# A change to a kernel

A Trainium2 kernel in Tile for eight cores. Each change is traced through the code before it is run; then its result is given, and at the end why.

## The inputs

From the reference program:

~~~python
kernel_name = 'mk_audio_tower_d1_tok_audfeat512_r4_236433'
~~~

The reference program's inputs, by name, type and shape, before any split over the cores:

~~~text
x: bfloat16 [16, 64, 750]
L0_tok_w1: bfloat16 [202, 808]
L0_tok_b1: bfloat16 [808]
L0_tok_w2: bfloat16 [808, 128]
L0_tok_b2: bfloat16 [128]
L0_attn_W_qkv: bfloat16 [128, 1536]
L0_attn_W_out: bfloat16 [512, 128]
L0_attn_b_out: bfloat16 [128]
L0_ffn_Wr: bfloat16 [128, 8]
L0_ffn_W1: bfloat16 [8, 128, 512]
L0_ffn_b1: bfloat16 [8, 512]
L0_ffn_W2: bfloat16 [8, 512, 128]
L0_ffn_b2: bfloat16 [8, 128]
~~~

## The kernel

This version passes the check below.

~~~python
import math
import ml_dtypes
import numpy as np
import concourse.bass as bass
from concourse import mybir
from concourse.kernels.custom_comms.mesh import tile_mesh_allgather_device
F32 = mybir.dt.float32
F16 = mybir.dt.float16
BF = mybir.dt.bfloat16
ALU = mybir.AluOpType
AF = mybir.ActivationFunctionType
AX = mybir.AxisListType.X
GROUPS = [list(range(8))]
TINY = 1e-9
KWAYS = 16
ROUNDS = 5
WARM = 4
FAR = 0.25
PASSES = 10
BRANCHERS = [mybir.EngineType.PE, mybir.EngineType.Activation, mybir.EngineType.DVE, mybir.EngineType.Pool, mybir.EngineType.SP]
def input_shard_spec():
    return {"x": (("core_a", "core_b", "hbm"), None, None)}
def _dft_table():
    n = np.arange(200)[:, None]
    k = np.arange(101)[None, :]
    ang = 2.0 * np.pi * ((n * k) % 200) / 200.0
    c, s = np.cos(ang), -np.sin(ang)
    s[:, 0] = 0.0
    s[:, 100] = 0.0
    full = np.stack([c, s], axis=1)
    hi = full.astype(np.float16)
    lo = (full - hi.astype(np.float64)).astype(np.float16)
    t = np.stack([hi, lo], axis=1).reshape(2, 100, 2, 2, 101)
    return np.ascontiguousarray(t.transpose(1, 0, 2, 3, 4))
def kernel(tc, ins, outs):
    nc = tc.nc
    out = outs[0]
    dft_d = nc.inline_tensor(_dft_table(), name="dft_const")
    id_d = nc.inline_tensor(np.eye(128, dtype=np.float32), name="ident_const")
    sel = np.zeros((128, 4, 128), np.float16)
    for p in range(128):
        m = (p % 64) // 2
        if m < 4:
            sel[p, m, :] = -1.0
    sel_d = nc.inline_tensor(sel, name="sel_const")
    small = np.zeros((128, 64), np.float32)
    small[:, 0] = np.arange(128) % 16 + 1
    small[:, 8:24] = np.arange(128)[:, None] % 16 == np.arange(16)[None, :]
    small[:, 24] = -0.5
    small[:, 25] = TINY
    small[:, 26] = math.e
    small[:, 27] = 0.5
    small[:, 30 : 30 + ROUNDS] = 2.0 / (KWAYS + 1.0) ** np.arange(1, ROUNDS + 1)
    small[:, 28] = np.arange(128) > 0
    small[:, 29] = np.arange(128) == 0
    zero_d = nc.inline_tensor(np.zeros((1, 4096), ml_dtypes.bfloat16), name="zero_const")
    small_d = nc.inline_tensor(small, name="small_const")
    ij = np.add.outer(np.arange(9), np.arange(9)).astype(np.float32)
    ij[0, 0] = 1e-30
    rec_d = nc.inline_tensor(np.tile((1.0 / ij).reshape(1, 81), (128, 1)).astype(np.float32), name="rec_const")
    with (
        tc.sbuf_pool(name="const", bufs=1) as cst,
        tc.sbuf_pool(name="work", bufs=2) as wk,
        tc.sbuf_pool(name="one", bufs=1) as one,
        tc.psum_pool(name="ps", bufs=1) as pp,
    ):
        def ps2(shape, dtype=F32):
            return pp.tile(shape, dtype, name="pwide", tag="pwide", bufs=2)
        def psr(shape, dtype=F32):
            return pp.tile(shape, dtype, name="prow", tag="prow", bufs=2)
        def ps1(shape, dtype=F32):
            return pp.tile(shape, dtype, name="pnarrow", tag="pnarrow", bufs=2)
        nc.scalar.preload_act_table_set("natural_log_exp_and_others")
        xt = one.tile([128, 800], BF, name="xt")
        nc.sync.dma_start(out=xt[:, 0:750], in_=ins["x"][:].rearrange("b c f -> (b c) f"))
        idf = cst.tile([128, 128], F32, name="idf")
        nc.scalar.dma_start(out=idf[:], in_=id_d[:, :])
        dft = cst.tile([100, 2, 2, 2, 101], F16, name="dft")
        nc.scalar.dma_start(out=dft[:], in_=dft_d[:])
        small = cst.tile([128, 64], F32, name="small")
        nc.scalar.dma_start(out=small[:], in_=small_d[:, :])
        w1t = cst.tile([102, 2, 808], BF, name="w1t")
        w1 = ins["L0_tok_w1"]
        nc.sync.dma_start(out=w1t[0:101, 0, :], in_=w1[0:101, :])
        nc.sync.dma_start(out=w1t[0:101, 1, :], in_=w1[101:202, :])
        nc.sync.dma_start(out=w1t[101:102, 0, :], in_=ins["L0_tok_b1"][:].unsqueeze(0))
        w2t = cst.tile([102, 8, 128], BF, name="w2t")
        nc.sync.dma_start(out=w2t[0:101, :, :], in_=ins["L0_tok_w2"][:].rearrange("(m p) d -> p m d", p=101))
        nc.sync.dma_start(out=w2t[101:102, 0, :], in_=ins["L0_tok_b2"][:].unsqueeze(0))
        wqkv = cst.tile([128, 1536], BF, name="wqkv")
        nc.sync.dma_start(out=wqkv[:], in_=ins["L0_attn_W_qkv"][:, :])
        wo = cst.tile([128, 4, 128], BF, name="wo")
        nc.sync.dma_start(out=wo[:], in_=ins["L0_attn_W_out"][:].rearrange("(m p) d -> p m d", p=128))
        rec = cst.tile([128, 81], F32, name="rec")
        nc.sync.dma_start(out=rec[:], in_=rec_d[:, :])
        sel = cst.tile([128, 4, 128], F16, name="sel")
        nc.sync.dma_start(out=sel[:], in_=sel_d[:])
        bout = cst.tile([128, 128], BF, name="bout")
        nc.sync.dma_start(out=bout[:], in_=ins["L0_attn_b_out"][:].partition_broadcast(128))
        wr = cst.tile([128, 8], BF, name="wr")
        nc.sync.dma_start(out=wr[:], in_=ins["L0_ffn_Wr"][:, :])
        wr0 = cst.tile([128, 8], BF, name="wr0")
        nc.sync.dma_start(out=wr0[:], in_=ins["L0_ffn_Wr"][0, :].partition_broadcast(128))
        fw1 = cst.tile([128, 8, 512], BF, name="fw1")
        nc.sync.dma_start(out=fw1[1:128], in_=ins["L0_ffn_W1"][:, 1:128, :].rearrange("e d f -> d e f"))
        nc.sync.dma_start(out=fw1[0:1], in_=ins["L0_ffn_b1"][:].unsqueeze(0))
        g1_0 = one.tile([128, 8, 4, 256], BF, name="g1_0")
        fw0 = g1_0[:, 0:4].rearrange("p a c t -> p (a c t)").rearrange("p (e f) -> p e f", e=8)
        nc.sync.dma_start(out=fw0[1:128], in_=ins["L0_ffn_W1"][:, 0, :].partition_broadcast(127))
        nc.sync.dma_start(out=fw0[0:1], in_=zero_d[:, :].rearrange("o (e f) -> o e f", e=8))
        fw2 = cst.tile([128, 8, 4, 128], BF, name="fw2")
        nc.sync.dma_start(out=fw2[:], in_=ins["L0_ffn_W2"][:].rearrange("e (p c) d -> p e c d", c=4))
        fb2 = cst.tile([8, 128], BF, name="fb2")
        nc.sync.dma_start(out=fb2[:], in_=ins["L0_ffn_b2"][:, :])
        nc.vector.memset(xt[:, 750:800], 0.0)
        ones_h = cst.tile([128, 128], F16, name="ones_h")
        nc.vector.memset(ones_h[:], 1.0)
        warm_in = cst.tile([128, 512], F16, name="warm_in")
        nc.vector.memset(warm_in[:], 1.0)
        def keep_warm(dst, n):
            for _ in range(n):
                nc.tensor.matmul(dst, ones_h[:], warm_in[:, 0 : dst.shape[1]], start=True, stop=True)
        idb = cst.tile([128, 128], BF, name="idb")
        nc.vector.tensor_copy(idb[:], idf[:])
        idh = cst.tile([128, 128], F16, name="idh")
        nc.vector.tensor_copy(idh[:], idf[:])
        featA = one.tile([102, 512], F16, name="featA")
        nc.gpsimd.memset(featA[:], 1.0)
        featB = one.tile([101, 512], F16, name="featB")
        h1T = one.tile([102, 8, 512], F16, name="h1T")
        nc.gpsimd.memset(h1T[:, 0, :], 1.0)
        ones_f = cst.tile([128, 128], F32, name="ones_f")
        nc.gpsimd.memset(ones_f[:], 1.0)
        t16 = [one.tile([128, 128], F16, name=f"t16_{u}") for u in range(4)]
        cnd = [one.tile([128, 8, 2, 9], F32, name=f"cnd_{u}") for u in range(4)]
        rst = cst.tile([128, 16, 9], F32, name="rst")
        nc.gpsimd.memset(rst[:], 1.0)
        nc.gpsimd.memset(rst[:, :, 0:1], 0.0)
        for u in range(4):
            nc.gpsimd.memset(t16[u][:], 0.0)
            nc.gpsimd.memset(cnd[u][:, :, 0, 0:1], -1.0)
            nc.gpsimd.memset(cnd[u][:, :, 1, 0:1], 0.0)
        nc.gpsimd.tensor_scalar_mul(w1t[0:101, 1, :], w1t[0:101, 1, :], -4.0)
        def ln_stats(src):
            st = wk.tile([128, 6], F32, name="st", tag="st", bufs=4)
            mv = wk.tile([128, 2], F32, name="mv", tag="mv", bufs=4)
            nc.vector.bn_stats(st[:], src)
            nc.vector.bn_aggr(mv[:], st[:])
            rs = wk.tile([128, 1], F32, name="rs", tag="rs", bufs=4)
            nc.gpsimd.tensor_scalar_add(rs[:], mv[:, 1:2], 1e-5)
            nc.gpsimd.tensor_tensor(rs[:], rs[:], small[:, 24:25], ALU.pow)
            return src, mv, rs
        def ln_apply(ln, dstT, room=False, ps=ps1):
            src, mv, rs = ln
            xn = wk.tile([128, 128], F16, name="xn", tag="xn", bufs=3)
            nc.vector.tensor_scalar(xn[:], src, mv[:, 0:1], rs[:], ALU.subtract, ALU.mult)
            pq = ps([128, 128], F16)
            nc.tensor.transpose(pq[:], xn[:], idh[:])
            if room:
                nc.scalar.activation(dstT, pq[:], AF.Identity, bias=small[:, 29:30], scale=small[:, 28:29])
            else:
                nc.scalar.copy(dstT, pq[:])
        hres = one.tile([128, 512], F32, name="hres")
        hatt = one.tile([128, 512], F32, name="hatt")
        far = one.tile([128, 32], F32, name="far")
        taus = one.tile([128, 32], F32, name="taus")
        xnT = one.tile([128, 512], F16, name="xnT")
        x2T = one.tile([128, 512], F16, name="x2T")
        wvT = cst.tile([128, 4, 128], BF, name="wvT")
        wvo = cst.tile([128, 2, 4, 128], F16, name="wvo")
        pdft, sqs, rs_, tt, qs = [], {}, {}, {}, {}
        def square(b):
            pd = pdft[b]
            sq = wk.tile([101, 2, 256], F32, name="sq", tag="sq")
            nc.scalar.activation(sq[:], pd[:], AF.Square, bias=small[0:101, 25:26])
            ss = wk.tile([101, 256], F32, name="ss", tag="pb")
            nc.vector.scalar_tensor_tensor(ss[:], sq[:, 0, :], 1e-18, sq[:, 1, :], ALU.max, ALU.add)
            lg = wk.tile([101, 256], F32, name="lg", tag="pa")
            nc.scalar.activation(lg[:], ss[:], AF.Ln)
            r = wk.tile([101, 256], F32, name="r", tag="r")
            nc.scalar.activation(r[:], lg[:], AF.Exp, scale=0.5)
            nc.gpsimd.tensor_copy(featA[0:101, b * 256 : b * 256 + 256], r[:])
            rs_[b] = r
        def half_angle(b):
            pd = pdft[b]
            den = wk.tile([101, 256], F32, name="den", tag="pd")
            ai = wk.tile([101, 256], F32, name="ai", tag="pc")
            nc.scalar.activation(ai[:], pd[:, 1, :], AF.Abs)
            nc.vector.tensor_tensor(den[:], ai[:], rs_[b][:], ALU.add)
            ld = wk.tile([101, 256], F32, name="ld", tag="pa")
            nc.scalar.activation(ld[:], den[:], AF.Ln)
            inv = wk.tile([101, 256], F32, name="inv", tag="pb")
            nc.scalar.activation(inv[:], ld[:], AF.Exp, scale=-1.0)
            return inv
        def tangent(b, inv):
            pd = pdft[b]
            t = wk.tile([101, 256], F32, name="t", tag="pd")
            nc.vector.scalar_tensor_tensor(t[:], pd[:, 0, :], TINY, inv[:], ALU.add, ALU.mult)
            q = wk.tile([101, 256], F32, name="q", tag="pc")
            nc.vector.tensor_scalar(q[:], pd[:, 1, :], 0.0, 0.5, ALU.is_ge, ALU.subtract)
            tt[b], qs[b] = t, q
        def angle(b):
            at = wk.tile([101, 256], F32, name="at", tag="pa")
            nc.scalar.activation(at[:], tt[b][:], AF.Arctan)
            nc.vector.scalar_tensor_tensor(featB[:, b * 256 : b * 256 + 256], at[:], math.pi / 4, qs[b][:], ALU.subtract, ALU.mult)
        def hidden(b, mh):
            cs = slice(b * 256, (b + 1) * 256)
            ph = ps2([101, 4, 256])
            for mm in range(4):
                ms = slice((mh * 4 + mm) * 101, (mh * 4 + mm + 1) * 101)
                nc.tensor.matmul(ph[:, mm, :], w1t[0:102, 0, ms], featA[:, cs], start=True, stop=False)
                nc.tensor.matmul(ph[:, mm, :], w1t[0:101, 1, ms], featB[:, cs], start=False, stop=True)
            nc.scalar.activation(h1T[0:101, mh * 4 : mh * 4 + 4, cs], ph[:], AF.Gelu)
        def embed(b):
            p2 = ps1([128, 2, 128])
            for t in range(2):
                ts_ = slice(b * 256 + t * 128, b * 256 + t * 128 + 128)
                for m in range(8):
                    k = 102 if m == 0 else 101
                    nc.tensor.matmul(p2[:, t, :], h1T[0:k, m, ts_], w2t[0:k, m, :], start=(m == 0), stop=(m == 7))
            return p2
        def norm1_stats(b, p2):
            lns = [ln_stats(p2[:, t, :]) for t in range(2)]
            nc.vector.tensor_tensor(
                hres[:, b * 256 : b * 256 + 256].rearrange("p (t d) -> p t d", t=2), p2[:],
                bout[:].unsqueeze(1).to_broadcast([128, 2, 128]), ALU.add)
            return lns
        def norm1(b, lns):
            for t in range(2):
                ln_apply(lns[t], xnT[:, b * 256 + t * 128 : b * 256 + t * 128 + 128], ps=psr)
        with tc.manual_schedule(engines={mybir.EngineType.PE, mybir.EngineType.DVE}):
            keep_warm(psr([128, 64])[:], 40)
            pt = ps1([100, 2, 4, 128], BF)
            for s in range(4):
                for kc in range(2):
                    nc.tensor.transpose(pt[:, kc, s, :], xt[:, s * 200 + kc * 100 : s * 200 + kc * 100 + 100], idb[:])
            xT = one.tile([100, 2, 2, 2, 64, 2], BF, name="xT")
            for b in range(2):
                for sh in range(2):
                    src = pt[:, :, 2 * sh : 2 * sh + 2, b * 64 : (b + 1) * 64]
                    dst = xT[:, :, b, :, :, sh]
                    if sh == 0:
                        nc.vector.tensor_copy(dst, src)
                    else:
                        nc.scalar.copy(dst, src)
            keep_warm(psr([128, 512])[:], 3)
            for b in range(2):
                pd = ps1([101, 2, 256])
                rhs = xT[:, :, b].rearrange("p k a c d -> p k (a c d)")
                for ri in range(2):
                    for i in range(4):
                        kc, hl = i // 2, i % 2
                        nc.tensor.matmul(pd[:, ri, :], dft[:, kc, hl, ri, :], rhs[:, kc, :], start=(i == 0), stop=(i == 3))
                pdft.append(pd)
            square(0)
            square(1)
            invs = [half_angle(0), half_angle(1)]
            keep_warm(psr([128, 512])[:], 9)
            pw = psr([128, 4, 128], BF)
            for m in range(4):
                nc.tensor.transpose(pw[:, m, :], wqkv[:, 1024 + m * 128 : 1152 + m * 128], idb[:])
            tangent(0, invs[0])
            nc.vector.tensor_copy(wvT[:], pw[:])
            tangent(1, invs[1])
            keep_warm(psr([128, 512])[:], 7)
            pv = ps2([128, 2, 4, 128])
            for m in range(4):
                for hf in range(2):
                    sl = slice(hf * 64, hf * 64 + 64)
                    nc.tensor.matmul(pv[:, hf, m, :], wvT[sl, m, :], wo[sl, m, :], start=True, stop=True)
            nc.vector.tensor_copy(wvo[:, 0], pv[:, 0])
            keep_warm(psr([128, 512])[:], 4)
            angle(0)
            angle(1)
            nc.vector.tensor_copy(wvo[:, 1], pv[:, 1])
            hidden(0, 0)
            hidden(0, 1)
            hidden(1, 0)
            hidden(1, 1)
            p2 = [embed(0), embed(1)]
            stats1 = [norm1_stats(b, p2[b]) for b in range(2)]
            norm1(0, stats1[0])
        w1u = cst.tile([128, 8, 512], F16, name="w1u")
        def fold(*es):
            for e in es:
                nc.gpsimd.tensor_tensor(w1u[:, e, :], fw1[:, e, :], fw0[:, e, :], ALU.subtract)
        ways_h = cst.tile([128, KWAYS], F16, name="ways_h")
        wrd = cst.tile([128, 8], F16, name="wrd")
        wrr = cst.tile([128, 128], F16, name="wrr")
        bnd = cst.tile([128, 1], F32, name="bnd")
        lgx = one.tile([128, 514], F32, name="lgx")
        def router_prep():
            nc.vector.tensor_copy(ways_h[:], small[:, 8 : 8 + KWAYS])
            nc.vector.tensor_tensor(wrd[:], wr[:], wr0[:], ALU.subtract)
            nc.vector.tensor_copy(wrr[:].rearrange("p (e k) -> p e k", k=16), wrd[:].unsqueeze(2).to_broadcast([128, 8, 16]))
            wsq = cst.tile([128, 8], F32, name="wsq")
            nc.vector.tensor_tensor(wsq[:], wr[:], wr[:], ALU.mult)
            wsr = cst.tile([128, 128], F32, name="wsr")
            nc.vector.tensor_copy(wsr[:].rearrange("p (e k) -> p e k", k=16), wsq[:].unsqueeze(2).to_broadcast([128, 8, 16]))
            return wsr
        def router_bound(wsr):
            pn = ps1([128, 1])
            nc.tensor.matmul(pn[:], wsr[:], ones_f[:, 0:1], start=True, stop=True)
            nc.vector.tensor_scalar(bnd[:], pn[:], 128.0 * 1.02, 1e-12, ALU.mult, ALU.add)
            nc.gpsimd.tensor_tensor(lgx[:, 512:513], bnd[:], small[:, 27:28], ALU.pow)
            nc.gpsimd.tensor_scalar_mul(lgx[:, 513:514], lgx[:, 512:513], -1.0)
        qT = one.tile([128, 4, 512], F16, name="qT")
        kT = one.tile([128, 4, 512], F16, name="kT")
        vp = one.tile([128, 2, 2, 8, 128], F16, name="vp")
        def att_qk(b):
            pq, pk = ps2([128, 4, 256]), ps2([128, 4, 256])
            for mp in range(2):
                for w0, p in ((0, pq), (512, pk)):
                    for m in (2 * mp, 2 * mp + 1):
                        nc.tensor.matmul(p[:, m, :], wqkv[:, w0 + m * 128 : w0 + m * 128 + 128], xnT[:, b * 256 : b * 256 + 256], start=True, stop=True)
            return pq, pk
        def att_qk_copy(b, pqk, k_engine):
            for mp in range(2):
                ms, cs = slice(2 * mp, 2 * mp + 2), slice(b * 256, b * 256 + 256)
                nc.scalar.mul(qT[:, ms, cs], pqk[0][:, ms], 0.125)
                if k_engine == "v":
                    nc.vector.tensor_copy(kT[:, ms, cs], pqk[1][:, ms])
                else:
                    nc.scalar.copy(kT[:, ms, cs], pqk[1][:, ms])
        def att_v(b):
            for t in range(2):
                pv = ps2([128, 8, 128])
                for hh in range(2):
                    nc.tensor.matmul(
                        pv[:, hh * 4 : hh * 4 + 4, :].rearrange("p a d -> p (a d)"),
                        xnT[:, b * 256 + t * 128 : b * 256 + t * 128 + 128],
                        wvo[:, hh].rearrange("p a d -> p (a d)"),
                        start=True, stop=True,
                    )
                nc.scalar.copy(vp[:, b, t], pv[:])
        class Unit:
            def __init__(self, u):
                self.u, self.b = u, u // 2
                self.c, self.t16 = cnd[u], t16[u]
                self.q, self.k = qT, kT
                self.pz = {}
            def cols(self):
                return self.queries()
            def keys(self, jt):
                return slice(self.b * 256 + jt * 128, self.b * 256 + jt * 128 + 128)
            def queries(self):
                return slice(self.u * 128, self.u * 128 + 128)
            def rows(self, r):
                mp, hf = r // 2, r % 2
                sl = slice(hf * 64, hf * 64 + 64)
                pz = psr([128, 2, 256])
                for mm in range(2):
                    m = mp * 2 + mm
                    nc.tensor.matmul(pz[:, mm, :], qT[sl, m, self.u * 128 : self.u * 128 + 128], kT[sl, m, self.b * 256 : self.b * 256 + 256], start=True, stop=True)
                self.pz[r] = pz
            def tops(self, r):
                mp, hf = r // 2, r % 2
                for mm in range(2):
                    g = hf * 4 + mp * 2 + mm
                    for a in range(2):
                        nc.vector.max(self.c[:, g, a, 1:9], self.pz[r][:, mm, a * 128 : a * 128 + 128])
            def cands(self):
                cum = wk.tile([128, 8, 2, 9], F32, name="cum", tag="cum")
                nc.vector.tensor_tensor_scan(
                    cum[:].rearrange("p g a i -> p (g a i)"), rst[:].rearrange("p g i -> p (g i)"),
                    self.c[:].rearrange("p g a i -> p (g a i)"), 0.0, ALU.mult, ALU.add)
                self.cb = wk.tile([128, 8, 81], F32, name="cb", tag="cb")
                cb4 = self.cb[:].rearrange("p g (i j) -> p g i j", j=9)
                nc.gpsimd.tensor_tensor(
                    cb4, cum[:, :, 0, :].unsqueeze(3).to_broadcast([128, 8, 9, 9]),
                    cum[:, :, 1, :].unsqueeze(2).to_broadcast([128, 8, 9, 9]), ALU.add)
                nc.gpsimd.tensor_tensor(self.cb[:], self.cb[:], rec[:].unsqueeze(1).to_broadcast([128, 8, 81]), ALU.mult)
            def start(self):
                self.tau = taus[:, self.u * 8 : self.u * 8 + 8]
                nc.vector.reduce_max(self.tau, self.cb[:], AX)
            def tau_rows(self, warm=0):
                self.tau_copy()
                self.tau_turn(warm)
            def tau_copy(self):
                view = self.t16[:].rearrange("p (h m l) -> p h m l", h=2, l=2)
                tv = self.tau.rearrange("p (h m) -> p h m", h=2)
                nc.vector.tensor_copy(view[:, :, 0:4, 0], tv)
                nc.vector.tensor_tensor(view[:, :, 0:4, 1], tv, view[:, :, 0:4, 0], ALU.subtract)
            def tau_turn(self, warm=0):
                ptau = ps1([128, 512])
                keep_warm(ptau[:, 128:512], warm)
                nc.tensor.matmul(ptau[:, 0:128], self.t16[:], idh[:], start=True, stop=True)
                self.tT = wk.tile([128, 128], F16, name="tT", tag="tT", bufs=4)
                nc.scalar.copy(self.tT[:], ptau[:, 0:128])
            def relu_pass(self, engines):
                self.aT = wk.tile([128, 2, 8, 128], F16, name="aT", tag="aT", bufs=3)
                for jt in range(2):
                    pz = ps2([128, 2, 4, 128])
                    for m in range(4):
                        for hf in range(2):
                            sl = slice(hf * 64, hf * 64 + 64)
                            nc.tensor.matmul(pz[:, hf, m, :], sel[sl, m, :], self.tT[sl, :], start=True, stop=False)
                        for hf in range(2):
                            sl = slice(hf * 64, hf * 64 + 64)
                            nc.tensor.matmul(pz[:, hf, m, :], self.k[sl, m, self.keys(jt)], self.q[sl, m, self.cols()], start=False, stop=True)
                    src = pz[:].rearrange("p h m i -> p (h m) i")
                    if engines[jt] == "a":
                        nc.scalar.activation(self.aT[:, jt], src, AF.Relu)
                    else:
                        nc.vector.tensor_scalar_max(self.aT[:, jt], src, 0.0)
            def marks(self):
                self.mk = wk.tile([128, 2, 8, 128], F16, name="mk", tag="mk")
                for jt in range(2):
                    nc.vector.tensor_single_scalar(self.mk[:, jt], self.aT[:, jt], 0.0, ALU.is_gt)
            def sums(self):
                self.psk = ps1([128, 2, 8])
                for w, src in ((0, self.aT), (1, self.mk)):
                    for g in range(8):
                        for jt in range(2):
                            nc.tensor.matmul(self.psk[:, w, g : g + 1], src[:, jt, g, :], ones_h[:, 0:1], start=(jt == 0), stop=(jt == 1))
            def newton(self, check=False):
                rk = wk.tile([128, 8], F32, name="rk", tag="rk")
                nc.vector.tensor_scalar_max(rk[:], self.psk[:, 1, :], 1.0)
                nc.vector.reciprocal(rk[:], rk[:])
                dl = wk.tile([128, 8], F32, name="dl", tag="dl")
                nc.vector.scalar_tensor_tensor(dl[:], self.psk[:, 0, :], -1.0, rk[:], ALU.add, ALU.mult)
                nc.vector.tensor_tensor(self.tau, self.tau, dl[:], ALU.add)
                if check:
                    nc.gpsimd.tensor_scalar_mul(rk[:], rk[:], FAR)
                    nc.gpsimd.tensor_tensor(far[:, self.u * 8 : self.u * 8 + 8], dl[:], rk[:], ALU.subtract)
            def values(self):
                self.po = ps1([128, 128])
                n = 0
                for jt in range(2):
                    for g in range(8):
                        nc.tensor.matmul(self.po[:], self.aT[:, jt, g, :], vp[:, self.b, jt, g, :], start=(n == 0), stop=(n == 15))
                        n += 1
            def norm(self):
                h = hatt[:, self.queries()]
                nc.vector.tensor_tensor(h, self.po[:], hres[:, self.queries()], ALU.add)
                self.ln = ln_stats(h)
            def finish(self):
                ln_apply(self.ln, x2T[:, self.queries()], True)
        class AnyUnit(Unit):
            def __init__(self, b, t):
                self.b, self.t, self.t16 = b, t, t16[0]
                self.tau = taus[:, bass.ds(b * 16 + t * 8, 8)]
                self.q = wk.tile([128, 4, 128], F16, name="qs", tag="qs")
                self.k = wk.tile([128, 4, 256], F16, name="ks", tag="ks")
                nc.scalar.copy(self.q[:], qT[:, :, self.queries()])
                nc.vector.tensor_copy(self.k[:], kT[:, :, bass.ds(b * 256, 256)])
            def keys(self, jt):
                return slice(jt * 128, jt * 128 + 128)
            def cols(self):
                return slice(0, 128)
            def queries(self):
                return bass.ds(self.b * 256 + self.t * 128, 128)
            def values(self):
                self.po = ps1([128, 128])
                for n in range(16):
                    jt, g = n // 8, n % 8
                    v = vp[:, bass.ds(self.b, 1), jt, g, :].rearrange("p o d -> p (o d)")
                    nc.tensor.matmul(self.po[:], self.aT[:, jt, g, :], v, start=(n == 0), stop=(n == 15))
        un = [Unit(u) for u in range(4)]
        ysb = one.tile([128, 8, 4, 128], BF, name="ysb")
        fw1v = w1u[:].rearrange("d e (p c) -> d e p c", c=4)
        g1 = [g1_0, {}]
        EARLY_UP, EARLY_DOWN = 4, 2
        def ffn_up(b, e):
            pf = ps2([128, 4, 256])
            for fc in range(4):
                nc.tensor.matmul(pf[:, fc, :], fw1v[:, e, :, fc], x2T[:, b * 256 : b * 256 + 256], start=True, stop=True)
            if b:
                g1[1][e] = wk.tile([128, 4, 256], BF, name="g1_1", tag="g1_1", bufs=5)
                dst = g1[1][e][:]
            else:
                dst = g1[0][:, e]
            nc.scalar.activation(dst, pf[:], AF.Gelu)
        def ffn_down(b, e, engine="a"):
            rest = ffn_down_begin(b, e)
            rest(engine)
        def ffn_down_begin(b, e):
            g = g1[1][e][:] if b else g1[0][:, e]
            py = psr([128, 2, 128])
            def token_tile(t):
                for fc in range(4):
                    nc.tensor.matmul(py[:, t, :], g[:, fc, t * 128 : t * 128 + 128], fw2[:, e, fc, :], start=(fc == 0), stop=(fc == 3))
            def rest(engine):
                token_tile(1)
                if engine:
                    down_copy(b, e, py, engine)
                return py
            token_tile(0)
            return rest
        def down_copy(b, e, py, engine):
            if engine == "a":
                nc.scalar.copy(ysb[:, e, b * 2 : b * 2 + 2], py[:])
            else:
                nc.vector.tensor_copy(ysb[:, e, b * 2 : b * 2 + 2], py[:])
        def logits(lo, hi):
            plr = ps1([128, hi - lo])
            nc.tensor.matmul(plr[:], wrr[:], x2T[:, lo:hi], start=True, stop=True)
            nc.vector.tensor_copy(lgx[:, lo:hi], plr[:])
        def at(u):
            return un[u] if 0 <= u < 4 else None
        with tc.manual_schedule(engines={mybir.EngineType.PE, mybir.EngineType.Activation, mybir.EngineType.DVE, mybir.EngineType.Pool}):
            pqk = att_qk(0)
            norm1(1, stats1[1])
            att_qk_copy(0, pqk, "v")
            for r in range(2):
                un[0].rows(r)
            un[0].tops(0)
            un[0].rows(2)
            un[0].tops(1)
            un[0].rows(3)
            att_qk_copy(1, att_qk(1), "a")
            un[0].tops(2)
            un[1].rows(0)
            un[0].tops(3)
            un[1].rows(1)
            un[0].cands()
            fold(0, 1, 2)
            att_v(0)
            un[1].tops(0)
            un[1].rows(2)
            un[1].tops(1)
            un[1].rows(3)
            att_v(1)
            un[1].tops(2)
            un[2].rows(0)
            isfar = one.tile([128, 32], F32, name="isfar")
            nfar = one.tile([128, 1], F32, name="nfar")
            anyfar = one.tile([1, 1], mybir.dt.int32, name="anyfar")
            def find_far():
                nc.vector.tensor_scalar(isfar[:], far[:], 0.0, None, ALU.is_gt, ALU.add, accum_out=nfar[:])
                pfar = ps1([1, 1])
                nc.tensor.matmul(pfar[:], nfar[:], ones_f[:, 0:1], start=True, stop=True)
                nc.vector.tensor_copy(anyfar[:], pfar[:])
            un[0].start()
            un[0].tau_rows(WARM)
            for w in range(4):
                A, B, G, C, D = at(w), at(w - 1), at(w - 2), at(w + 1), at(w + 2)
                A.relu_pass("aa")
                if w >= 2:
                    B.sums()
                    if w == 3:
                        un[0].finish()
                    B.newton(True)
                    B.tau_rows()
                    if C:
                        C.start()
                        C.tau_copy()
                    A.marks()
                    B.relu_pass("av")
                    if C:
                        C.tau_turn()
                    G.values()
                    G.norm()
                    if w == 2:
                        wsr = router_prep()
                    else:
                        router_bound(wsr)
                    continue
                if w == 0:
                    C.tops(3)
                    D.rows(1)
                    C.cands()
                    fold(3, 4)
                if B:
                    B.sums()
                if D:
                    D.tops(0)
                    D.rows(2)
                if B:
                    B.newton(True)
                    B.tau_rows()
                if D:
                    D.tops(1)
                    D.rows(3)
                A.marks()
                if B:
                    B.relu_pass("aa")
                D.tops(2)
                if w < 1:
                    un[3].rows(0)
                C.start()
                C.tau_rows(WARM)
                D.tops(3)
                if w < 1:
                    un[3].rows(1)
                D.cands()
                if w == 0:
                    fold(5, 6)
                if w == 1:
                    fold(7)
            un[3].sums()
            un[3].newton(True)
            un[3].tau_rows()
            un[1].finish()
            un[3].relu_pass("av")
            un[2].values()
            un[2].norm()
            ffn_up(0, 0)
            un[3].values()
            un[3].norm()
            ffn_up(0, 1)
            un[2].finish()
            find_far()
            ffn_up(0, 2)
            logits(0, 384)
            early = [ffn_down_begin(0, e)(None) for e in range(EARLY_DOWN)]
            flag = nc.values_load(anyfar[0:1, 0:1], engines=BRANCHERS, min_val=0, max_val=4096)
            un[3].finish()
            down_copy(0, 0, early[0], "v")
            logits(384, 512)
            down_copy(0, 1, early[1], "v")
            ffn_up(0, 3)
        with tc.If(flag > 0):
            with tc.For_i(0, 2, hint_engines=()) as lb, tc.For_i(0, 2, hint_engines=()) as lt_, tc.For_i(0, PASSES, hint_engines=()) as _:
                x = AnyUnit(lb, lt_)
                x.tau_rows()
                x.relu_pass("aa")
                x.marks()
                x.sums()
                x.newton()
                x.values()
                x.norm()
                x.finish()
            with tc.For_i(0, EARLY_UP, hint_engines=()) as e:
                pf = ps2([128, 4, 256])
                for fc in range(4):
                    nc.tensor.matmul(pf[:, fc, :], fw1v[:, bass.ds(e, 1), :, fc].rearrange("p o f -> p (o f)"), x2T[:, 0:256], start=True, stop=True)
                nc.scalar.activation(g1[0][:, bass.ds(e, 1)].rearrange("p o c t -> p (o c t)"), pf[:].rearrange("p c t -> p (c t)"), AF.Gelu)
            with tc.For_i(0, EARLY_DOWN, hint_engines=()) as e:
                py = psr([128, 2, 128])
                g = g1[0][:, bass.ds(e, 1)].rearrange("p o c t -> p (o c) t")
                for t in range(2):
                    for fc in range(4):
                        nc.tensor.matmul(py[:, t, :], g[:, fc, t * 128 : t * 128 + 128], fw2[:, bass.ds(e, 1), fc, :].rearrange("p o d -> p (o d)"), start=(fc == 0), stop=(fc == 3))
                nc.scalar.copy(ysb[:, bass.ds(e, 1), 0:2].rearrange("p o t d -> p (o t) d"), py[:])
            logits(0, 512)
        ex = one.tile([128, 514], F32, name="ex")
        with tc.collective(replica_groups=GROUPS, shared_outs=[ex[:]], sems=1) as cc:
            (recv,) = cc.sems
            inc = cc.remote_dma_broadcast_einops(ex[:], lgx[:], remote_sem=recv, rearrange="R (S k) t -> S (R k) t", sizes={"k": 16})
            cc.wait_inc(recv, inc, acquire=[ex[:]])
        lt = one.tile([128, 4, 8], F32, name="lt")
        mt = one.tile([128, 8], F32, name="mt")
        mr = one.tile([8, 1], F32, name="mr")
        md = one.tile([8, 8], F32, name="md")
        ed = one.tile([128, 4, 8], F32, name="ed")
        ms = one.tile([1, 16], F32, name="ms")
        ep = one.tile([128, 4, 8], F32, name="ep")
        def exp_begin(src, n):
            th_ = wk.tile([n, src.shape[1]], F32, name="th_", tag="th_")
            nc.scalar.activation(th_[:], src, AF.Tanh, scale=0.5)
            return th_
        def exp_end(dst, th_, n):
            dn = wk.tile([n, th_.shape[1]], F32, name="dn", tag="dn")
            nc.vector.tensor_scalar(dn[:], th_[:], -1.0, 1.0, ALU.mult, ALU.add)
            nc.vector.reciprocal(dn[:], dn[:])
            nc.vector.scalar_tensor_tensor(dst, th_[:], 1.0, dn[:], ALU.add, ALU.mult)
        sc = {}
        def token_logits():
            plt = ps1([128, 4, 8])
            for t in range(4):
                nc.tensor.matmul(plt[:, t, :], x2T[:, t * 128 : t * 128 + 128], wrd[:], start=True, stop=True)
            nc.vector.tensor_copy(lt[:], plt[:])
            nc.vector.reduce_max(mt[:], lt[:].rearrange("p t e -> p e t"), AX)
        def local_max():
            pm = ps1([8, 128])
            nc.tensor.transpose(pm[:], mt[:], idf[:])
            nc.vector.reduce_max(mr[:], pm[:], AX)
            nc.vector.tensor_scalar_mul(md[:], idf[0:8, 0:8], mr[:, 0:1])
        def numerators():
            pmb = ps1([128, 8])
            nc.tensor.matmul(pmb[:], ones_f[0:8, :], md[:], start=True, stop=True)
            nc.vector.tensor_tensor(ed[:], lt[:], pmb[:].unsqueeze(1).to_broadcast([128, 4, 8]), ALU.subtract)
            th_ = exp_begin(ed[:].rearrange("p t e -> p (t e)"), 128)
            nc.vector.tensor_copy(ms[:, 0:8], pmb[0:1, :])
            sc["local"] = th_
        def numerators_end():
            exp_end(ep[:].rearrange("p t e -> p (t e)"), sc["local"], 128)
        srch = {}
        def search_init():
            step = one.tile([128, ROUNDS], F32, name="step")
            nc.vector.tensor_scalar_mul(step[:], small[:, 30 : 30 + ROUNDS], ex[:, 512:513])
            th = wk.tile([128, 1], F32, name="th", tag="th")
            nc.vector.scalar_tensor_tensor(th[:], small[:, 0:1], step[:, 0:1], ex[:, 513:514], ALU.mult, ALU.add)
            srch.update(step=step, lo=ex[:, 513:514], th=th)
        def search_round(i, work, gap):
            step, lo = srch["step"], srch["lo"]
            jk = wk.tile([128, 512], F16, name="jk", tag="jk")
            ct = wk.tile([128, 1], F16, name="ct", tag="ct")
            with nc.allow_low_precision("counts up to 512 are exact in fp16"):
                nc.vector.tensor_scalar(jk[:], ex[:, 0:512], srch["th"][:, 0:1], None, ALU.is_ge, ALU.add, accum_out=ct[:])
            if i + 1 < ROUNDS:
                base = wk.tile([128, 1], F32, name="base", tag="base")
                nc.vector.scalar_tensor_tensor(base[:], small[:, 0:1], step[:, i + 1 : i + 2], lo, ALU.mult, ALU.add)
            gap()
            work()
            pc = ps1([128, KWAYS])
            nc.tensor.matmul(pc[:], ct[:, 0:1].to_broadcast([128, 128]), ways_h[:], start=True, stop=True)
            ge = wk.tile([128, KWAYS], F32, name="ge", tag="ge")
            ns = wk.tile([128, 1], F32, name="ns", tag="ns")
            nc.vector.tensor_scalar(ge[:], pc[:], 1023.5, None, ALU.is_ge, ALU.add, accum_out=ns[:])
            if i + 1 < ROUNDS:
                th = wk.tile([128, 1], F32, name="th", tag="th")
                nc.vector.scalar_tensor_tensor(th[:], ns[:], step[:, i : i + 1], base[:], ALU.mult, ALU.add)
                srch["th"] = th
            lo2 = wk.tile([128, 1], F32, name="lo", tag="lo")
            nc.vector.scalar_tensor_tensor(lo2[:], ns[:], step[:, i : i + 1], lo, ALU.mult, ALU.add)
            srch["lo"] = lo2[:]
        msg = one.tile([8, 16], F32, name="msg")
        def local_sums():
            sc["sums"] = ps1([1, 32])
            nc.tensor.matmul(sc["sums"][:], ones_f[:, 0:1], ep[:].rearrange("p t e -> p (t e)"), start=True, stop=True)
        def share_sums():
            nc.vector.reduce_sum(ms[:, 8:16], sc["sums"][:].rearrange("o (t e) -> o e t", e=8), AX)
            with tc.collective(replica_groups=GROUPS, shared_outs=[msg[:]], sems=1) as cc:
                (recv,) = cc.sems
                inc = cc.remote_dma_broadcast_einops(msg[:], ms[:], remote_sem=recv, repeat="R p c -> S (R p) c")
                cc.wait_inc(recv, inc, acquire=[msg[:]])
        ef = one.tile([128, 4, 8], F32, name="ef")
        gm = one.tile([8, 1], F32, name="gm")
        d = one.tile([8, 9], F32, name="d")
        sums8 = one.tile([8, 8], F32, name="sums8")
        pw_ = one.tile([8, 9], F32, name="pw_")
        sp = one.tile([8, 8], F32, name="sp")
        sm = one.tile([8, 1], F32, name="sm")
        md2 = one.tile([8, 8], F32, name="md2")
        def scale_turn():
            sc["pms"] = ps1([8, 2, 8])
            for i in range(2):
                nc.tensor.transpose(sc["pms"][:, i, :], msg[:, i * 8 : i * 8 + 8], idf[0:8, 0:8])
        def scale_exponents():
            pms = sc["pms"]
            nc.vector.reduce_max(gm[:], pms[:, 0, :], AX)
            nc.vector.tensor_scalar(d[:, 0:8], pms[:, 0, :], gm[:, 0:1], None, ALU.subtract)
            nc.vector.tensor_scalar(d[:, 8:9], mr[:], gm[:, 0:1], None, ALU.subtract)
            sc["th"] = exp_begin(d[:], 8)
            nc.vector.tensor_copy(sums8[:], pms[:, 1, :])
        def scale_total():
            exp_end(pw_[:], sc["th"], 8)
            nc.vector.tensor_tensor(sp[:], sums8[:], pw_[:, 0:8], ALU.mult)
        def scale_factors():
            nc.vector.reduce_sum(sm[:], sp[:], AX)
            nc.vector.reciprocal(sm[:], sm[:])
            nc.vector.tensor_scalar(md2[:], idf[0:8, 0:8], sm[:, 0:1], pw_[:, 8:9], ALU.mult, ALU.mult)
        def scale_numerators():
            pfb = ps1([128, 8])
            nc.tensor.matmul(pfb[:], ones_f[0:8, :], md2[:], start=True, stop=True)
            nc.vector.tensor_tensor(ef[:], ep[:], pfb[:].unsqueeze(1).to_broadcast([128, 4, 8]), ALU.mult)
        allt = one.tile([1, 8], F32, name="allt")
        def share_threshold():
            with tc.collective(replica_groups=GROUPS, shared_outs=[allt[:]], sems=1) as cc:
                (recv,) = cc.sems
                inc = cc.remote_dma_broadcast_einops(allt[:].rearrange("p (r c) -> p r c", c=1), srch["lo"][0:1, :], remote_sem=recv, repeat="R p c -> S p R c")
                cc.wait_inc(recv, inc, acquire=[allt[:]])
        wm = one.tile([128, 4, 8], F32, name="wm")
        wb = one.tile([128, 4, 8], F32, name="wb")
        wbh = one.tile([128, 4, 8], BF, name="wbh")
        wbT = one.tile([8, 4, 128], BF, name="wbT")
        mine = [one.tile([128, 2, 128], BF, name=f"mine{b}") for b in range(2)]
        every = [one.tile([128, 8, 256], BF, name=f"every{b}") for b in range(2)]
        dgs = {}
        def weights():
            pbt = ps1([128, 8])
            nc.tensor.matmul(pbt[:], ones_f[0:1, :], allt[:], start=True, stop=True)
            nc.vector.tensor_tensor(wm[:], lt[:], pbt[:].unsqueeze(1).to_broadcast([128, 4, 8]), ALU.is_ge)
            nc.vector.tensor_tensor(wb[:], wm[:], ef[:], ALU.mult)
            nc.vector.tensor_tensor(wbh[:], wm[:], ef[:], ALU.mult)
        def bias_weights():
            pbw = ps1([8, 4, 128], BF)
            for t in range(4):
                nc.tensor.transpose(pbw[:, t, :], wbh[:, t, :], idb[:])
            nc.scalar.copy(wbT[:], pbw[:])
        def diagonals(t):
            for e in (5, 0, 6, 1, 2, 7, 3, 4):
                dg = wk.tile([128, 128], BF, name="dg", tag="dg", bufs=32)
                if e == 5:
                    nc.gpsimd.tensor_scalar_mul(dg[:], idb[:], wb[:, t, e : e + 1])
                elif e > 5:
                    nc.scalar.mul(dg[:], idb[:], wb[:, t, e : e + 1])
                else:
                    nc.vector.tensor_scalar_mul(dg[:], idb[:], wb[:, t, e : e + 1])
                dgs[t, e] = dg
        def combine(b):
            pc2 = ps1([128, 2, 128])
            for t2 in range(2):
                t = b * 2 + t2
                for n, e in enumerate((0, 6, 1, 2, 7, 3, 4, 5)):
                    nc.tensor.matmul(pc2[:, t2, :], dgs[t, e][:], ysb[:, e, t, :], start=(n == 0), stop=False)
                nc.tensor.matmul(pc2[:, t2, :], wbT[:, t, :], fb2[:], start=False, stop=True)
            nc.vector.tensor_tensor(mine[b][:], pc2[:], hatt[:, b * 256 : b * 256 + 256].rearrange("p (t d) -> p t d", t=2), ALU.add)
        ups = [(0, e) for e in range(EARLY_UP, 8)] + [(1, e) for e in range(8)]
        downs = [(0, e) for e in range(EARLY_DOWN, 8)] + [(1, e) for e in range(8)]
        def up(n=1):
            for _ in range(n):
                ffn_up(*ups.pop(0))
        def down(engines):
            for engine in engines:
                ffn_down(*downs.pop(0), engine)
        halves = []
        def half_down():
            if halves:
                ffn_rest()
            else:
                halves.append(ffn_down_begin(*downs.pop(0)))
        def ffn_rest():
            if halves:
                halves.pop()("a")
        with tc.manual_schedule(engines={mybir.EngineType.PE, mybir.EngineType.Activation, mybir.EngineType.DVE}):
            token_logits()
            up()
            local_max()
            down("v")
            up()
            numerators()
            up()
            search_init()
            down("a")
            up()
            gaps = {0: numerators_end, 1: share_sums, 3: scale_exponents, 4: scale_total}
            for i in range(ROUNDS):
                search_round(i, ffn_rest, gaps.get(i, int))
                if i == 0:
                    local_sums()
                if i == 2:
                    scale_turn()
                if i == ROUNDS - 1:
                    share_threshold()
                    scale_factors()
                up()
                down("a")
                if i < ROUNDS - 1:
                    half_down()
            up()
            scale_numerators()
            down("a")
            up()
            down("a")
            up()
            weights()
            diagonals(0)
            down("a")
            bias_weights()
            diagonals(1)
            diagonals(2)
            combine(0)
            down("v" * len(downs))
            diagonals(3)
            combine(1)
        with tc.collective(replica_groups=GROUPS, shared_outs=[every[0][:], every[1][:]], sems=2) as cc:
            incs = []
            for b in range(2):
                incs.append(cc.remote_dma_broadcast_einops(
                    every[b][:], mine[b][:].rearrange("p t d -> p (t d)"), remote_sem=cc.sems[b], repeat="R p f -> S p R f"))
            for b in range(2):
                cc.wait_inc(cc.sems[b], incs[b], acquire=[every[b][:]])
        ov = out.rearrange("(r b) (p t) d -> p b r (t d)", r=8, b=2, t=2)
        for b in range(2):
            nc.sync.dma_start(out=ov[:, b, 0:4], in_=every[b][:, 0:4, :])
            nc.scalar.dma_start(out=ov[:, b, 4:8], in_=every[b][:, 4:8, :])
~~~

## The check

Each version is built for the chip and then run in the instruction-level simulator with its race detector on. The run must end, and the outputs must be finite and agree with the reference within bounds. A version can fail by a data race, a semaphore race, a deadlock, NaN or inf, wrong values, a read of memory that it has not written, or a refusal by the build. The simulator fills memory that was never written with NaN and refuses most reads of bytes that still belong to an earlier tile. Tile gives a tile its slot at its first write; tiles of one tag take their slots in the order in which the code first writes them, while other ready work may be reordered; a deadlock over slots is found when the kernel is built. The race detector takes semaphore waits and drains, with what follows from them, as order. Queue order serves between TensorE's matmuls and transposes, except in the row-tile case below; on another engine it does not order a compute instruction's write after an earlier compute instruction's read, whatever the distance. It also counts as data races, when nothing orders them, two engines on one PSUM bank and 32-partition quadrant, reads included; two matmuls from different row tiles of one tiling mode into one bank and quadrant; and two Pool instructions in which different Q7 cores both read or both write the same 16 partitions, the cores being counted from each operand's start partition. A wait on an engine's compute instruction covers its earlier compute instructions. Most reads of SBUF or PSUM bytes last written under another tensor's name are refused, padding included.

## Change 1, to the kernel above

~~~diff
--- before.py
+++ after.py
@@ -460,17 +460,21 @@
         ysb = one.tile([128, 8, 4, 128], BF, name="ysb")
         fw1v = w1u[:].rearrange("d e (p c) -> d e p c", c=4)
         g1 = [g1_0, {}]
-        EARLY_UP, EARLY_DOWN = 4, 2
+        EARLY_UP, EARLY_DOWN = 5, 2
         def ffn_up(b, e):
+            ffn_up_begin(b, e)()
+        def ffn_up_begin(b, e):
             pf = ps2([128, 4, 256])
             for fc in range(4):
                 nc.tensor.matmul(pf[:, fc, :], fw1v[:, e, :, fc], x2T[:, b * 256 : b * 256 + 256], start=True, stop=True)
-            if b:
-                g1[1][e] = wk.tile([128, 4, 256], BF, name="g1_1", tag="g1_1", bufs=5)
-                dst = g1[1][e][:]
-            else:
-                dst = g1[0][:, e]
-            nc.scalar.activation(dst, pf[:], AF.Gelu)
+            def gelu():
+                if b:
+                    g1[1][e] = wk.tile([128, 4, 256], BF, name="g1_1", tag="g1_1", bufs=5)
+                    dst = g1[1][e][:]
+                else:
+                    dst = g1[0][:, e]
+                nc.scalar.activation(dst, pf[:], AF.Gelu)
+            return gelu
         def ffn_down(b, e, engine="a"):
             rest = ffn_down_begin(b, e)
             rest(engine)
@@ -603,13 +607,15 @@
             find_far()
             ffn_up(0, 2)
             logits(0, 384)
+            last = ffn_up_begin(0, 3)
             early = [ffn_down_begin(0, e)(None) for e in range(EARLY_DOWN)]
             flag = nc.values_load(anyfar[0:1, 0:1], engines=BRANCHERS, min_val=0, max_val=4096)
             un[3].finish()
             down_copy(0, 0, early[0], "v")
             logits(384, 512)
             down_copy(0, 1, early[1], "v")
-            ffn_up(0, 3)
+            last()
+            ffn_up(0, 4)
         with tc.If(flag > 0):
             with tc.For_i(0, 2, hint_engines=()) as lb, tc.For_i(0, 2, hint_engines=()) as lt_, tc.For_i(0, PASSES, hint_engines=()) as _:
                 x = AnyUnit(lb, lt_)
@@ -814,7 +820,7 @@
             numerators()
             up()
             search_init()
-            down("a")
+            down("v")
             up()
             gaps = {0: numerators_end, 1: share_sums, 3: scale_exponents, 4: scale_total}
             for i in range(ROUNDS):
@@ -828,14 +834,12 @@
                     scale_factors()
                 up()
                 down("a")
-                if i < ROUNDS - 1:
+                if i < 2:
+                    up()
+                elif i < ROUNDS - 1:
                     half_down()
-            up()
             scale_numerators()
-            down("a")
-            up()
-            down("a")
-            up()
+            down("vavv")
             weights()
             diagonals(0)
             down("a")
~~~

### Trace

1. The diff, hunk by hunk.
   - `EARLY_UP, EARLY_DOWN = 5, 2`: changes the start of `ups` and the trip count of the repair loop over `g1_0`.
   - `ffn_up` is split: `ffn_up_begin` issues four matmuls into a `pwide` tile and returns `gelu`, which makes the `g1_1` tile (bufs=5) or picks a `g1_0` slice and runs the ScalarE Gelu.
   - In the early block, `last = ffn_up_begin(0, 3)` moves before the early downs, `last()` comes after the two `down_copy` calls, and `ffn_up(0, 4)` is added.
   - Before the search, `down("a")` becomes `down("v")`: a VectorE copy from `prow` to `ysb`.
   - In the round loop, `half_down()` for i = 0, 1 becomes `up()`.
   - After the loop three `up()` go, and two `down("a")` become `down("vavv")`.

2. Early block. Does holding (0,3)'s `pf` open starve `pwide` (2 slots)? PE order is up(0,2), the logits matmul, up(0,3), downs (0,0) and (0,1), the transpose of `un[3].finish`, the second logits matmul, up(0,4). Up(0,3) takes the slot of up(0,1), and up(0,4) takes that of up(0,2). Both Gelus stand earlier on ScalarE than `last()`. The `early` tiles hold the two `prow` slots, while `finish` and `logits` use `pnarrow`. This suspicion closes.

3. Is the operand of up(0,3) ready? It reads `x2T[:, 0:256]`, which is written by `un[0].finish()` and `un[1].finish()`, both placed earlier. `un[3].finish()` writes 384:512, which is disjoint. `w1u[:, 3]` comes from `fold(3, 4)` in trip w = 0, as does `w1u[:, 4]` for up(0,4). Written before read.

4. Repair branch. `For_i(0, EARLY_UP)` now runs e = 0..4 and rewrites `g1_0[:, 0..4]`, matching the five early ups. `fw0` aliases only `g1_0[:, 0:4]`, and slice 4 lies outside it. `ysb` 0 and 1 are rebuilt as before. Nothing is missing here.

5. Do the lists come out even? `ups` has 3 + 8 = 11 entries: (0,5), (0,6), (0,7), (1,0)..(1,7). Calls: 4 before the loop, 5 in the rounds, 2 for i < 2, making 11. `downs` has 6 + 8 = 14. Calls: 2 before the loop, 5 in the rounds, 2 begun by `half_down` (i = 2, 3; each finished by the next round's `ffn_rest`), 4 in "vavv", 1 after `diagonals(0)`, making 14. The final `"v" * len(downs)` is empty. No pop from an empty list, and all of `ysb` is written before `combine(0)` or before the batch that needs it.

6. The order by hand, since `g1_1` has five slots.
   - Before the loop: up(0,5), down(0,2), up(0,6), up(0,7), down(0,3), up(1,0).
   - Round 0: up(1,1), down(0,4), up(1,2).
   - Round 1: up(1,3), down(0,5), up(1,4).
   - Round 2: up(1,5), down(0,6), begin(0,7).
   - Round 3: rest(0,7), up(1,6), down(1,0), begin(1,1).
   - Round 4: rest(1,1), up(1,7), down(1,2).
   - Then downs (1,3)..(1,7).
   
   Each down still follows its own up.

7. How many `g1_1` tiles are live? (1,0)..(1,4) are written by the end of round 1 and fill the five slots. Up(1,5) in round 2 first writes a sixth. The first reader of tile (1,0) is down(1,0), in round 3, so no slot has been released when Gelu(1,5) comes up. In the kernel before the change, up(1,0)..up(1,4) ran one per round and down(1,0) came in round 2, so no sixth tile came before that read; the bound of 5 held there.

8. Can Gelu(1,5) merely wait until PE reaches down(1,0)? The block is `manual_schedule(engines={PE, Activation, DVE})`, so each of these queues keeps code order. The Trainium skill's PSUM page also says that ScalarE's queue is strict FIFO, so nothing behind Gelu(1,5) passes it.
   - PE after the matmuls of up(1,5): down(0,6) takes the `prow` slot of (0,4), whose ScalarE copy in round 0 is earlier. Begin(0,7) takes the slot of (0,5), copied in round 1, also before Gelu(1,5). Rest(0,7) adds its second token tile. Up(1,6) takes the `pwide` slot of up(1,4), whose Gelu is earlier. All of these can run.
   - Down(1,0) then needs a `prow` slot. The two are held by (0,6) and (0,7). (0,6) is freed by `nc.scalar.copy(ysb[:, e, ...], py[:])`, because `down("a")` in the loop uses engine "a", and that copy stands behind Gelu(1,5) on ScalarE. (0,7)'s copy, `halves.pop()("a")`, stands behind it too.

9. The ring closes. Gelu(1,5) waits for the release of `g1_1` tile (1,0). That release waits for the matmuls of down(1,0). Those wait for a `prow` slot from the copy of (0,6). That copy waits behind Gelu(1,5) on ScalarE. No timing breaks this, as every edge is a fixed queue order or a slot count.

10. Could another order help? The only `g1_1` readers before Gelu(1,5) would be downs of b = 1, and none precedes it in code. Tiles of one tag are first written in code order, so (1,5) cannot be given a slot another way.

11. The remaining places, briefly. `down("v")` before the search copies PSUM to SBUF on VectorE, which is legal. In "vavv", successive `prow` tiles alternate and each copy follows its own matmuls. The gaps at rounds 1, 3 and 4 are unchanged, and the collectives `share_sums` and `share_threshold` keep their `wait_inc` calls. No semaphore is altered.

12. Weighing. The early-block move, the repair loop and the counts close. The fault in steps 7 to 9 is certain on every schedule and is met when slots are assigned, before any data can be wrong. The forecast is a deadlock over `g1_1` and `prow` slots, found at build.

Verdict before the run: it deadlocks (chance of passing: 3 in 100).

### Result

The version deadlocked.

~~~text
concourse.bass_interp.DeadlockException: Deadlock detected!
Tile g1_1_1810 (needed by I-1811, InstActivation from kernel.py::476) is waiting for a slot of tag 'g1_1' (without tag= or offset=, a tile's tag is its name) of pool 'work' (bufs=5); all of that tag's slots are held by g1_1_1699, g1_1_1726, g1_1_1743, g1_1_1769, g1_1_1786.
Tile prow_1859 (needed by I-1860, InstMatmult from kernel.py::486) is waiting for a slot of tag 'prow' (without tag= or offset=, a tile's tag is its name) of pool 'ps' (bufs=2); all of that tag's slots are held by prow_1812, prow_1822.
If the tiles on a line above must be live at the same time, raise bufs= for their tag or give some of them another tag.
Core 0, ins I-1821, InstTensorCopy from kernel.py::496 deadlocked waiting for instruction I-1811, InstActivation from kernel.py::476 to start in instruction I-1821
Core 0, ins I-1836, InstActivation from kernel.py::657 deadlocked waiting for instruction I-1821, InstTensorCopy from kernel.py::496 to start in instruction I-1836
Core 0, ins I-1842, InstTensorCopy from kernel.py::496 deadlocked waiting for instruction I-1836, InstActivation from kernel.py::657 to start in instruction I-1842
Core 0, ins I-1858, InstActivation from kernel.py::476 deadlocked waiting for instruction I-1811, InstActivation from kernel.py::476 to start in instruction I-1858
Core 0, ins I-1858, InstActivation from kernel.py::476 deadlocked waiting for instruction I-1842, InstTensorCopy from kernel.py::496 to start in instruction I-1858
Core 0, ins I-1861, InstMatmult from kernel.py::486 deadlocked waiting for instruction I-1860, InstMatmult from kernel.py::486 to start in instruction I-1861
Core 0, ins I-1862, InstMatmult from kernel.py::486 deadlocked waiting for instruction I-1861, InstMatmult from kernel.py::486 to start in instruction I-1862
Core 0, ins I-1865, InstMatmult from kernel.py::486 deadlocked waiting for instruction I-1864, Ins
~~~

## Trying a fix

Steps 7 to 9 found it: Gelu(1,5) is I-1811 needing g1_1_1810 with bufs=5 full; prow_1859 for I-1860 is down(1,0), blocked by prow_1812 and prow_1822. Up(1,6) also precedes down(1,0), so seven slots cover every tile written before the first release.

~~~diff
--- before.py
+++ after.py
@@ -470,5 +470,5 @@
             def gelu():
                 if b:
-                    g1[1][e] = wk.tile([128, 4, 256], BF, name="g1_1", tag="g1_1", bufs=5)
+                    g1[1][e] = wk.tile([128, 4, 256], BF, name="g1_1", tag="g1_1", bufs=7)
                     dst = g1[1][e][:]
                 else:
~~~

Tiles (1,0) to (1,6) each get their own slot, and (1,7) in round 4 follows down(1,0) in round 3. No Gelu then waits for a later down, so the copies that free prow run. The cost is two more slots of 2 KiB per partition; a count of the printed tiles gives roughly 195 KiB against about 208 usable. The remaining risk is an uncounted allocation or a fault hidden behind the deadlock, which seems small. Chance of passing: 90 in 100.

The patched version passed the check.

The run confirms that seven `g1_1` slots end the deadlock and that the printed tiles still fit; the patched version was not run on a chip. The patch cures the fault for the check and adds no wait. It keeps every line of the change's issue order and gives up 4 KiB per partition for two more tiles. By the issue order, a sixth slot alone would already break this ring: Gelu(1,5) could run, the copies of (0,6) and (0,7) stand before Gelu(1,6) on ScalarE, and down(1,0) could then free a slot for it; that was not run. Another place to mend is the `if i < 2` line, at the price of part of the change. Turning its `up()` calls back into `half_down()` alone would not do, because the counts of `up()` and of downs in step 5 would have to be made even again.

## Why change 1 failed

The deciding rule comes from the code: a tag holds at most `bufs` live tiles, and under `tc.manual_schedule`, on an engine listed in `engines=`, a write that waits for a slot holds everything behind it in the block on its engine. Before the change, `half_down()` in rounds 0 and 1 kept the downs ahead: only (1,0) to (1,2) had been issued when down(1,0) came in round 2. The limit of five was never reached before a release. After the change the sixth write, Gelu(1,5), waits for down(1,0), which waits for a `prow` slot that only a ScalarE copy behind that Gelu can free.

On a chip. The build stops while the instructions are being ordered, so no program exists and nothing reaches a chip.

The trace in hindsight. The forecast was right. Steps 6 to 9 decided it: the issue order, the full slots after round 1, and the ring back to ScalarE's order. Step 5's counts of 11 ups and 14 downs also hold.

The pass of the patched version settles for the simulator the doubts closed in steps 2, 3, 5 and 11: the early block's open `pwide` tile and its operands, the list counts and the VectorE copies. The repair loop's five trips (step 4) stand under `tc.If(flag > 0)`, and nothing printed shows that this arm was taken, so there only the reading of the code speaks. No second fault showed.

To carry over. When producers are moved ahead of consumers under a fixed engine order, count the tiles of the producer's tag written before its first reader, and, where they exceed `bufs`, check whether the reader needs anything, such as its own slot, from an instruction queued behind the blocked producer.
